# A change to a kernel

A Trainium2 kernel in raw Bass. Each change is traced through the code before it is run; then its result is given, and at the end why.

## The inputs

From the reference program:

~~~python
kernel_name = 'mk_gps_d2_gnn_r16_c71a63'
~~~

The reference program's inputs, by name, type and shape:

~~~text
x: float32 [625, 512]
src: int32 [20000]
dst: int32 [20000]
edge_weight: float32 [20000]
L0_gnn_weight: float32 [512, 512]
L0_mix_Wq: float32 [512, 512]
L0_mix_bq: float32 [512]
L0_mix_Wk: float32 [512, 512]
L0_mix_bk: float32 [512]
L0_mix_Wv: float32 [512, 512]
L0_mix_bv: float32 [512]
L0_mix_Wp: float32 [512, 512]
L0_mix_bp: float32 [512]
L0_ffn_ln1_g: float32 [512]
L0_ffn_ln1_b: float32 [512]
L0_ffn_Wq: float32 [512, 512]
L0_ffn_bq: float32 [512]
L0_ffn_Wk: float32 [512, 512]
L0_ffn_bk: float32 [512]
L0_ffn_Wv: float32 [512, 512]
L0_ffn_bv: float32 [512]
L0_ffn_Wo: float32 [512, 512]
L0_ffn_bo: float32 [512]
L0_ffn_gate_W: float32 [512, 8]
L0_ffn_gate_b: float32 [8]
L0_ffn_W1: float32 [8, 512, 2048]
L0_ffn_b1: float32 [8, 2048]
L0_ffn_W2: float32 [8, 2048, 512]
L0_ffn_b2: float32 [8, 512]
L1_gnn_Wq: float32 [2, 512, 512]
L1_gnn_bq: float32 [2, 512]
L1_gnn_Wk: float32 [2, 512, 512]
L1_gnn_Wv: float32 [2, 512, 512]
L1_gnn_Wo: float32 [2, 512, 512]
L1_gnn_bo: float32 [2, 512]
L1_gnn_W1: float32 [2, 128, 512]
L1_gnn_b1: float32 [2, 128]
L1_gnn_W2: float32 [2, 512, 128]
L1_gnn_b2: float32 [2, 512]
L1_gnn_g1: float32 [2, 512]
L1_gnn_beta1: float32 [2, 512]
L1_gnn_g2: float32 [2, 512]
L1_gnn_beta2: float32 [2, 512]
L1_gnn_ln_g: float32 [512]
L1_gnn_ln_b: float32 [512]
L1_mix_qkv_weight: float32 [1536, 512]
L1_mix_proj_weight: float32 [512, 512]
L1_mix_proj_bias: float32 [512]
L1_ffn_Wg: float32 [512, 8]
L1_ffn_W1: float32 [8, 512, 128]
L1_ffn_b1: float32 [8, 128]
L1_ffn_W2: float32 [8, 128, 512]
L1_ffn_b2: float32 [8, 512]
~~~

## The kernel

This version passes the check below. Parts that the changes do not touch are left out, as marked.

~~~python
from contextlib import ExitStack
import concourse.bass as bass
from concourse import mybir
F32 = mybir.dt.float32
BF16 = mybir.dt.bfloat16
FP16 = mybir.dt.float16
I32 = mybir.dt.int32
U32 = mybir.dt.uint32
F32R = mybir.dt.float32r
ALU = mybir.AluOpType
ACT = mybir.ActivationFunctionType
AX = mybir.AxisListType.X
N = 625
D = 512
P = 128
KC = D // P
NC = 5
# ... lines 18 to 25 stand in the diff
TT = 64
MAXT = (N + EX * (TT - 1)) // TT
KT = -(-N // TT)
F1 = 128
HD = 64
# ... lines 31 to 38 stand in the diff
COLS = {}
_n = 0
for _name, _w in [("mix_bq", 4), ("ln1_g", 4), ("ln1_b", 4), ("ffn_bq", 4), ("ffn_bk", 4)] + [
        (f"{v}{l}", w) for l in range(2) for v, w in
# ... lines 43 to 45 left out
    _n += _w
NCOL = _n
ROWS = {n: i for i, n in enumerate(
    ["mix_bk", "mix_bv", "mix_bp", "ffn_bv", "ffn_bo", "ln1_g", "ln1_b", "ln_g", "ln_b", "proj_b"])}
# ... lines 50 to 57 stand in the diff
    ("wo1", 8, "v"), ("nv", 5, "a"), ("ffa1", 2, "a"), ("ffb1", 8, "v"), ("nkv", 4, "v"), ("gN", 5, "a"),
    ("no", 10, "v"), ("noT", 5, "a"),
    ("np", 5, "v"), ("zT", 5, "a"), ("gate1", 1, "v"), ("h1a", 4, "v"), ("pb", 4, "a"), ("h1b", 12, "v"),
    ("o1", 5, "v"),
]
UNIT = []
FIRST = {}
COUNT = {s: k for s, k, _ in STAGES}
for _s, _k, _e in STAGES:
    FIRST[_s] = len(UNIT)
    UNIT += [_e[i % len(_e)] for i in range(_k)]
def freed_count(engine, unit):
    return sum(e == engine for e in UNIT[:unit + 1])
def build(nc, ins, out):
    ctx = ExitStack()
    with ctx:
        def sem(name):
            return ctx.enter_context(nc.semaphore(name))
        def sb(name, shape, dt=F32):
            return ctx.enter_context(nc.sbuf_tensor(name, shape, dt))
        xres = sb("xres", [NP, NC, D])
        cnt_adj = sb("cnt_adj", [NP, NC, N])
        ident = sb("ident", [P, P])
        cols = sb("cols", [P, NCOL])
        rows = sb("rows", [NP, len(ROWS), D])
        gate_b = sb("gate_b", [NP, EX])
        onesf = sb("onesf", [P, P])
        upper = sb("upper", [NP, NP])
        twos = sb("twos", [EX, NP])
        b2rows = sb("b2rows", [EX, D])
        gateW = sb("gateW", [P, KC * EX + WMIN])
        gateW1 = sb("gateW1", [P, KC * EX + WMIN])
        ffW1 = sb("ffW1", [P, KC, F1])
# ... lines 91 to 102 stand in the diff
            for d in dims:
                n *= d
            v = arena[0:p, off:off + n]
            if len(dims) == 2:
                return v.rearrange("p (a b) -> p a b", b=dims[1])
            if len(dims) == 3:
                return v.rearrange("p (a b c) -> p a b c", b=dims[1], c=dims[2])
            return v
        o_ring = 8192
        o_T = o_ring + 2 * KC * D
        o_N = o_T + 3 * KC * N
        o_A = o_N + 3 * NC * D
        o_M = o_A + 8500
# ... lines 116 to 125 stand in the diff
                n *= d
# ... lines 127 to 133 stand in the diff
                return v.rearrange("p (a b) -> p a b", b=dims[1])
# ... lines 135 to 151 stand in the diff
        kt = [at(o_A + (2 + i) * N, P, N) for i in range(2)]
        o_v = o_A + 4 * N
        vv = [at(o_v + i * NC * P, NP, NC, P) for i in range(2)]
        o_s = o_v + 2 * NC * P
        Sx = [[at(o_s + (2 * u + h) * N, NP, N) for h in range(2)] for u in range(3)]
        o_p = o_s + 6 * N
        PT = at(o_p, NP, 2 * NC, 2 * NP)
# ... lines 159 to 165 stand in the diff
        Q2 = at(o_N + NC * D, P, KC, N)
        N4 = at(o_M, NP, NC, D)
        hid = at(o_A, P, N)
        GN = at(o_A + 3000, NP, NC, D)
        EW1 = [at(0, P, KC, FF), at(o_ring + 8192, P, KC, FF)]
        EW2 = [at(o_ring, P, FC, D), at(o_ring + 16384, P, FC, D)]
        o_E = o_ring + 3 * 8192
        xs = at(o_E, TT, D)
        xsT = at(o_E + 1024, P, KC, TT)
        hT = at(o_E + 1280, P, FC, TT)
        hs = at(o_E + 2304, P, FF // 2)
        ys = at(o_E + 3328, P, D // 2)
        eb2 = [at(o_E + 3584 + i * D // 2, P, D // 2) for i in range(2)]
        assert o_E + 3584 + D <= AR
        yg = at(o_N, NP, NC, D)
        l1W1 = at(0, P, KC, EX * F1)
        l1W2 = at(4096, P, EX, D)
        oa[0] = o_A
        pbl = take(NP, 2, NC, P)
        PB = take(P, 2, N)
        hb = take(P, 4, 320)
        h1T = at(o_T + KC * N, P, EX, N)
        psum = ctx.enter_context(nc.psum_tensor("psum", [P, 8 * 512], F32))
        def bank(b, p, w, off=0):
            return psum[0:p, 512 * b + off:512 * b + off + w]
        xs_dram = nc.dram_tensor("token_rows", [(MAXT + 2) * TT, D], F32, kind="Internal").ap()
        ys_dram = nc.dram_tensor("expert_rows", [MAXT * TT, D], F32, kind="Internal").ap()
        unit_full, freed_a, freed_v = sem("unit_full"), sem("freed_a"), sem("freed_v")
        ld_edges, ld_x, ld_const = sem("ld_edges"), sem("ld_x"), sem("ld_const")
# ... lines 195 to 213 stand in the diff
                "wq", "wk", "wv", "proj", "qk", "vc", "tail", "score", "max", "exp", "sum", "prob", "pT", "pTc",
                "av", "ctx")})
        gates_ready, slots_ready, scattered, zero_rows = (
            sem("gates_ready"), sem("slots_ready"), sem("scattered"), sem("zero_rows"))
        gathered = [sem(f"gathered{c}") for c in range(NC)]
        M = {n: sem(f"moe_{n}") for n in (
            "first0", "first1", "second0", "second1", "xs", "xsT", "xsTv", "h", "hs", "hT", "ha", "y", "yv",
            "st", "done")}
        p_top, pb_l = sem("p_top"), sem("pb_l")
        gl_in, gl_out = sem("gl_in"), sem("gl_out")
        h_in, h_g = sem("h_in"), sem("h_g")
        l1w, b2w = sem("l1w"), sem("b2w")
        x_done, stored = sem("x_done"), sem("stored")
        def full(eng, stage, i):
            eng.wait_ge(unit_full, FIRST[stage] + i % COUNT[stage] + 1)
        def stage_out(eng, stage, upto=None):
            last = FIRST[stage] + (COUNT[stage] if upto is None else upto) - 1
            for e, s in (("a", freed_a), ("v", freed_v)):
                if e in UNIT[FIRST[stage]:last + 1]:
                    eng.wait_ge(s, freed_count(e, last))
        def unit_bank(stage, i):
            return (FIRST[stage] + i) % 8
# ... lines 236 to 242 left out
        def _(sp):
            sp.dma_start(srci, ins["src"]).then_inc(ld_edges, 16)
            sp.dma_start(dsti, ins["dst"]).then_inc(ld_edges, 16)
            sp.dma_start(wgt, ins["edge_w"]).then_inc(ld_edges, 16)
            sp.dma_start(xres[:], ins["x"]).then_inc(ld_x, 16)
# ... lines 248 to 253 stand in the diff
            sp.dma_start(gateW[:, 0:KC * EX], ins["gateW"]).then_inc(ld_const, 16)
            sp.dma_start(gateW1[:, 0:KC * EX], ins["gateW1"]).then_inc(ld_const, 16)
            def ring_load(n):
                full(sp, RING[n - 2][1], -1)
                sp.dma_start(ring[n % 2], ins[RING[n][0]]).then_inc(ld_ring[n % 2], 16)
            def attention_loads(a, name, between=lambda: None):
# ... lines 260 to 265 left out
                    if i:
                        sp.wait_ge(s["proj"], 6 * (i - 1) + 6)
                    sp.dma_start(aw[:, 2:3], ins[name][i][:, 2:3]).then_inc(s["wv"], 16)
                load(0)
# ... lines 270 to 282 stand in the diff
            def second_weights(buf, expert):
                sp.dma_start(EW2[buf], ins["moeW2"][expert]).then_inc(M[f"second{buf}"], 16)
                for q in range(2):
# ... lines 286 to 288 left out
            full(sp, "ao", -1)
            second_weights(0, 0)
            full(sp, "gate0", -1)
# ... lines 292 to 295 left out
            with sp.Fori(0, EX // 2 - 1) as i:
                for buf in range(2):
                    end = sp.value_load(tiles[0:1, 1, bass.ds(i * 2 + (buf + 1), 1)], min_val=1, max_val=MAXT)
                    sp.wait_ge(M["h"], end * 2)
                    first_weights(buf, i * 2 + (buf + 2))
                    sp.wait_ge(M["yv"], end + 1)
# ... lines 302 to 317 left out
            full(sp, "ffb0", -1)
            ff_loads(1)
            stage_out(sp, "ffa0")
            stage_out(sp, "ffb0")
            attention_loads(2, "att2")
            for n in range(11, 12):
                ring_load(n)
            sp.wait_ge(x_done, NC)
            sp.dma_start(out, xres[:]).then_inc(stored, 16)
# ... lines 327 to 358 stand in the diff
                full(pool, "tT", c)
                pool.tensor_tensor(N3[:, c, :], N3[:, c, :], row("ln1_g"), ALU.mult).then_inc(token_rows, 1)
            for c in range(NC):
                pool.wait_ge(token_rows, c + 1)
                pool.tensor_tensor(N3[:, c, :], N3[:, c, :], row("ln1_b"), ALU.add).then_inc(token_rows, 1)
            pool.wait_ge(token_rows, 2 * NC)
            pool.wait_ge(zero_rows, 16 * (2 * MAXT + 1))
            pool.wait_ge(M["st"], 16)
# ... lines 367 to 376 left out
            with pool.Fori(0, total_tiles) as g:
                pool.wait_ge(M["xsT"], g + 2)
                pool.dma_start(xs, xs_dram[bass.ds((g + 2) * TT, TT), :]).then_inc(M["xs"], 16)
                pool.wait_ge(M["yv"], g + 2)
                for q in range(2):
                    pool.dma_start(ys_dram[bass.ds(g * TT, TT), q * (D // 2):(q + 1) * (D // 2)],
                                   ys[q * TT:(q + 1) * TT, :]).then_inc(M["st"], 16)
            pool.wait_ge(M["st"], total_tiles * 32 + 16)
            pool.wait_ge(M["xs"], total_tiles * 16 + 32)
            pool.wait_ge(M["yv"], total_tiles + 1)
            pool.nop().then_inc(M["done"], 1)
            for c in range(NC):
                pool.indirect_dma_start(
                    out=yg[:, c, :], out_offset=None, in_=ys_dram,
                    in_offset=bass.IndirectOffsetOnAxis(ap=idx[:, c:c + 1], axis=0)).then_inc(gathered[c], 16)
            pool.wait_ge(ln_out, 4 * NC)
            for n, name in enumerate(["ln_b", "proj_b"]):
                for c in range(NC):
                    if n:
                        pool.wait_ge(x_biased, c + 1)
                    pool.tensor_tensor(xres[:, c, :], xres[:, c, :], row(name), ALU.add).then_inc(x_biased, 1)
# ... lines 398 to 400 left out
        def _(pe):
            def take_bank(stage, i):
                n = FIRST[stage] + i
                if n >= 8:
                    e = UNIT[n - 8]
                    pe.wait_ge(freed_a if e == "a" else freed_v, freed_count(e, n - 8))
                return n % 8
            def rows_to_cols(stage, src, ready):
                for c in range(NC):
# ... lines 410 to 413 left out
                    mm.then_inc(unit_full, 1)
            def ring_ready(n):
                pe.wait_ge(ld_ring[n % 2], 16 * (n // 2 + 1))
            def product_rows(stage, srcT, n):
                ring_ready(n)
                for c in range(NC):
                    b = take_bank(stage, c)
                    for k in range(KC):
# ... lines 422 to 487 stand in the diff
                for m in range(KC):
                    b = take_bank(stage, m)
                    for c in range(NC):
                        pe.matmul(bank(b, P, P), kr[:, c, m * P:(m + 1) * P], vr[:, c, m * P:(m + 1) * P],
                                  start=(c == 0), stop=(c == NC - 1))
                    for c in range(NC):
                        mm = pe.matmul(bank(b, P, WMIN, P), kr[:, c, m * P:(m + 1) * P], onesf[0:NP, 0:WMIN],
                                       start=(c == 0), stop=(c == NC - 1))
                    mm.then_inc(unit_full, 1)
            def query_products(stage, qT, w):
                for c in range(NC):
                    for h in range(2):
# ... lines 500 to 503 left out
                        mm.then_inc(unit_full, 1)
# ... lines 505 to 515 left out
            def attention(a, srcT):
# ... lines 517 to 560 left out
                def turned(u):
# ... lines 562 to 635 left out
            with pe.Fori(0, EX // 2) as i:
                for par in range(2):
                    k = pe.value_load(tiles[0:1, 0, bass.ds(i * 2 + par, 1)], min_val=1, max_val=KT)
                    b0 = pe.value_load(tiles[0:1, 1, bass.ds(i * 2 + par, 1)], min_val=0, max_val=MAXT - 1)
# ... lines 640 to 722 left out
            for w in range(2):
                for h in range(2):
# ... lines 725 to 728 left out
                    mm.then_inc(unit_full, 1)
            hidden("h1b", COUNT["h1a"])
            for c in range(NC):
# ... lines 732 to 738 left out
                pe.matmul(bank(b, NP, D), twos[:], b2rows[:], start=False, stop=True).then_inc(unit_full, 1)
        @block.scalar
        def _(act):
            def chunk_view(b):
                return bank(b, P, KC * NP).rearrange("p (k n) -> p k n", k=KC)
            def cols_out(stage, dst):
                for c in range(NC):
                    full(act, stage, c)
                    act.activation(dst[:, :, c * NP:(c + 1) * NP], chunk_view(unit_bank(stage, c)),
                                   ACT.Copy).then_inc(freed_a, 1)
            def rows_out(stage, dst, func=ACT.Copy):
                for c in range(NC):
                    full(act, stage, c)
                    act.activation(dst[:, c, :], bank(unit_bank(stage, c), NP, D), func).then_inc(freed_a, 1)
            def deviation(n):
# ... lines 754 to 791 stand in the diff
            def attention(a, bk):
                s = A[a]
                def projected(i, n):
                    act.wait_ge(s["proj"], 6 * i + n + 1)
                    o, w = HALF[n // 2]
                    src = bank(6 + n % 2, P, w)
                    if n in (0, 3):
                        act.activation(qt[i % 2][:, o:o + w], src, ACT.Identity, bias=nbq[:, i + a * KC:i + a * KC + 1],
                                       scale=-ASCALE).then_inc(s["qk"], 1)
                    elif bk:
                        act.activation(kt[i % 2][:, o:o + w], src, ACT.Identity, bias=col(bk, i)).then_inc(s["qk"], 1)
                    else:
                        act.activation(kt[i % 2][:, o:o + w], src, ACT.Copy).then_inc(s["qk"], 1)
# ... lines 805 to 810 left out
                def turned_out(u):
                    if u >= 2:
                        act.wait_ge(s["av"], u - 1)
                    for h in range(2):
                        act.wait_ge(s["pT"], 3 * u + h + 1)
                        act.activation(PT[:, u % 2 * NC:u % 2 * NC + 4, h * NP:(h + 1) * NP],
                                       bank(3 + h, NP, 4 * NP).rearrange("p (j n) -> p j n", j=4),
                                       ACT.Copy).then_inc(s["pTc"], 1)
                    act.wait_ge(s["pT"], 3 * u + 3)
                    act.activation(PT[:, u % 2 * NC + 4, :], bank(5, NP, 2 * NP), ACT.Copy).then_inc(s["pTc"], 1)
# ... lines 821 to 849 left out
            with act.Fori(0, EX) as e:
                k = act.value_load(tiles[0:1, 0, bass.ds(e, 1)], min_val=1, max_val=KT)
                b0 = act.value_load(tiles[0:1, 1, bass.ds(e, 1)], min_val=0, max_val=MAXT - 1)
                with act.Fori(0, k) as j:
                    g = b0 + j
                    act.wait_ge(M["y"], g + 1)
                    for b in range(2):
                        act.wait_ge(M["hT"], g * 2 + b + 1)
                        for j4 in range(4):
                            for q in range(2):
                                f = q * (FC // 2) + b * 4 + j4
                                done = act.activation(hT[:, f, :], bank(2 + b, P, TT, P * j4 + TT * q),
# ... lines 862 to 894 left out
            for w in range(2):
                for h, (o, n) in enumerate([(0, 4 * NP), (4 * NP, NP)]):
                    full(act, "pb", 2 * w + h)
                    act.activation(PB[:, w, o:o + n], bank(unit_bank("pb", 2 * w + h), P, n), ACT.Copy).then_inc(freed_a, 1)
# ... lines 899 to 905 left out
        def _(ve):
            done = [0]
            def link(ins_):
                done[0] += 1
                ins_.then_inc(dve, 1)
                ve.wait_ge(dve, done[0])
            def chunk_stats(src, c):
                return ve.bn_stats(small[0:NP, 6 * c:6 * c + 6], src[:, c, :])
            def layer_norm(n, src, dst, stats=True):
# ... lines 915 to 921 left out
                mv = small[0:NP, 50:60].rearrange("p (c t) -> p c t", t=2)
                ve.tensor_scalar(small[0:NP, 30:35], mv[:, :, 1], EPS, None, ALU.add).then_inc(ln_var, 1)
                ve.wait_ge(ln_sd, n + 1)
                link(ve.reciprocal(small[0:NP, 60:65], small[0:NP, 40:45]))
                for c in range(NC):
                    i_ = ve.tensor_scalar(dst[:, c, :], src[:, c, :], mv[:, c, 0:1], small[0:NP, 60 + c:61 + c],
# ... lines 928 to 992 stand in the diff
                o, w = HALF[h]
                full(ve, "mq", n)
                b = unit_bank("mq", n)
                ve.tensor_scalar(fm[:, 0, 0:w], bank(b, P, w), col("mix_bq", m), 0.0, ALU.add, ALU.min).then_inc(fm_min, 1)
                link(ve.tensor_scalar(fm[:, 2, 0:w], bank(b, P, w), col("mix_bq", m), 1.0, ALU.add, ALU.add))
                ve.wait_ge(fm_exp, n + 1)
# ... lines 999 to 1004 stand in the diff
                ve.tensor_scalar(fm[0:NP, 0, :], fm[0:NP, 2, :], 0.0, None, ALU.min).then_inc(fm_min, 1)
                ve.wait_ge(fm_exp, 8 + c + 1)
                ve.scalar_tensor_tensor(N1[:, c, :], fm[0:NP, 2, :], 1.0, fm[0:NP, 1, :], ALU.add,
                                        ALU.max).then_inc(freed_v, 1)
                ve.wait_ge(freed_v, freed_count("v", FIRST["mk"] + c))
            for c in range(NC):
                full(ve, "mv", c)
                ve.tensor_tensor(N3[:, c, :], bank(unit_bank("mv", c), NP, D), row("mix_bv"), ALU.add).then_inc(freed_v, 1)
            def diagonal_blocks(stage, hd, turn):
                ve.wait_ge(bd_zero, turn)
                for m in range(KC):
# ... lines 1016 to 1021 left out
                    i_.then_inc(freed_v, 1)
# ... lines 1023 to 1189 left out
            with ve.Fori(0, EX // 2) as i:
                for par in range(2):
                    k = ve.value_load(tiles[0:1, 0, bass.ds(i * 2 + par, 1)], min_val=1, max_val=KT)
                    b0 = ve.value_load(tiles[0:1, 1, bass.ds(i * 2 + par, 1)], min_val=0, max_val=MAXT - 1)
# ... lines 1194 to 1209 left out
            def batch_norm(n, g, beta):
# ... lines 1211 to 1217 left out
                mv = small[:, 460:468].rearrange("p (m t) -> p m t", t=2)
# ... lines 1219 to 1337 left out
~~~

## The check

Each version is built for the chip and then run in the instruction-level simulator with its race detector on. The run must end, and the outputs must be finite and agree with the reference within bounds. A version can fail by a data race, a semaphore race, a deadlock, NaN or inf, wrong values, a read of memory that it has not written, or a refusal by the build. The simulator fills memory that was never written with NaN and refuses most reads of bytes that still belong to an earlier tile.

## Change 1, to the kernel above

~~~diff
--- before.py
+++ after.py
@@ -18,8 +18,11 @@
 NP = N // NC
 EDGES = 20000
 ET = EDGES // NP
-GT = 4
-EG = ET // GT
+GT = 3
+TP = ET + GT - 1
+DW = 32
+NW = -(-N // DW)
+SW = N + GT
 EX = 8
 FF = 2048
 FC = FF // P
@@ -31,8 +34,6 @@
 PAIRS = D // (2 * HD)
 ASCALE = HD ** -0.5
 HALF = [(0, 312), (312, 313)]
-EVEN = [(0, 312), (312, 314)]
-WIDE = [(0, 512), (512, 113)]
 WMIN = 64
 NO_EDGE = 1.0e30
 EPS = 1e-5
@@ -50,8 +51,8 @@
 RING = [("gnnW", "hp"), ("mixWq", "mq"), ("mixWk", "mk"), ("mixWv", "mv"), ("mixWp", "mp"), ("ffnWo", "ao"),
         ("gnnWo0", "wo0"), ("m1k", "nk"), ("m1q", "nq"), ("gnnWo1", "wo1"), ("m1v", "nv"), ("m1p", "np")]
 STAGES = [
-    ("xnT0", 5, "a"), ("hp", 5, "a"), ("WT", 10, "av"), ("agg", 5, "v"),
-    ("mq", 8, "v"), ("mk", 5, "v"), ("mv", 5, "v"), ("mkv", 4, "v"), ("mo", 10, "v"), ("moT", 5, "a"),
+    ("xnT0", 5, "a"), ("hp", 5, "a"), ("mq", 8, "v"), ("cntR", 10, "v"), ("agg", 5, "v"),
+    ("mk", 5, "v"), ("mv", 5, "v"), ("mkv", 4, "v"), ("mo", 10, "v"), ("moT", 5, "a"),
     ("mp", 5, "v"), ("yT", 5, "a"), ("ao", 5, "v"), ("tT", 5, "a"), ("gate0", 1, "v"), ("rank", 1, "v"),
     ("xnT1", 5, "a"),
     ("wo0", 8, "v"), ("nk", 5, "a"), ("ffa0", 2, "a"), ("ffb0", 8, "v"), ("nq", 8, "a"),
@@ -91,12 +92,9 @@
         ffW2 = sb("ffW2", [P, D])
         small = sb("small", [P, 688])
         idx = sb("idx", [NP, NC], U32)
-        bounds = sb("bounds", [1, 2, EX], I32)
         tiles = sb("tiles", [1, 3, EX], I32)
-        AR = 8192 + 30901
-        with nc.sbuf_tensor("one_dst", [NP, GT, 3, P], F32R) as one_dst_r, \
-                nc.sbuf_tensor("one_src", [NP, GT, N + 1], F32R) as one_src_r:
-            pass
+        EW1_SIZE = KC * FF
+        AR = EW1_SIZE + 30901
         arena = sb("arena", [P, AR])
         def at(off, p, *dims):
             n = 1
@@ -116,10 +114,14 @@
         ring = [at(o_ring + i * KC * D, P, KC, D) for i in range(2)]
         T1, T2, T3 = [at(o_T + i * KC * N, P, KC, N) for i in range(3)]
         N1, N2, N3 = [at(o_N + i * NC * D, NP, NC, D) for i in range(3)]
-        Wrows = at(o_M, NP, NC, N)
-        assert o_M + NC * N <= AR
-        WT = at(o_T + KC * N, NP, NC, N)
-        oa = [o_A]
+        WT = at(o_N + 2 * NC * D, NP, NC, N)
+        o_D = o_N + 2 * NC * D + NC * N + 3
+        assert o_D + TP * 2 * DW <= AR
+        hot_dst = arena[0:NP, o_D:o_D + TP * 2 * DW].bitcast(BF16)
+        hot_dst4 = hot_dst.rearrange("p (t v d) -> p t v d", v=4, d=DW)
+        o_cnt = EW1_SIZE - NC * N
+        cntT = at(o_cnt, NP, NC, N)
+        oa = [0]
         def take(p, *dims, dt=F32):
             n = 1
             for d in dims:
@@ -127,7 +129,7 @@
             w = n if dt in (F32, I32) else (n + 1) // 2
             v = arena[0:p, oa[0]:oa[0] + w]
             oa[0] += w
-            assert oa[0] <= o_M
+            assert oa[0] <= AR
             if dt != F32:
                 v = v.bitcast(dt)[:, 0:n]
             if len(dims) == 2:
@@ -135,17 +137,27 @@
             if len(dims) == 3:
                 return v.rearrange("p (a b c) -> p a b c", b=dims[1], c=dims[2])
             return v
+        one_src = take(NP, GT, SW, dt=BF16)
         srci, dsti = take(NP, ET, dt=I32), take(NP, ET, dt=I32)
         wgt = take(NP, ET)
-        srcf, dstf, dstr = take(NP, ET), take(NP, ET), take(NP, NC, ET)
-        wpart = take(NP, 2, ET)
-        ind, ind2 = take(NP, NC, ET), take(NP, NC, ET)
-        iota_src, iota_dst = take(NP, N + 1, dt=FP16), take(NP, NP + 1, dt=BF16)
+        win_i, low_i = take(NP, ET, dt=I32), take(NP, ET, dt=I32)
+        win, srcf, key = take(NP, ET), take(NP, ET), take(NP, TP)
+        w_hi, w_mid, w_rest = take(NP, ET), take(NP, ET), take(NP, ET)
+        low = take(NP, TP, dt=FP16)
+        w_part = take(NP, 3, TP, dt=BF16)
+        iota_src, iota_dst = take(NP, SW + 1, dt=FP16), take(NP, DW, dt=FP16)
+        iota_w = take(ET // 2, NW)
+        iota_t = take(NW, 2, ET)
         zero_bf = take(NP, P, dt=BF16)
         zero_rows_sb = take(TT, D)
-        iota_g = take(1, 2, EG)
-        g_cnt, g_a, g_b = [take(1, NC, EG) for i in range(3)]
-        g_lo, g_hi, g_n = [take(1, NC) for i in range(3)]
+        t_lo, t_hi = take(ET // 2, 2), take(ET // 2, 2)
+        t_in = take(ET // 2, 2, NW)
+        w_scan = take(NW, ET)
+        w_end = take(NW, 8)
+        w_cols = take(NW, 3)
+        n_i = take(NW, 2, dt=I32)
+        bounds = take(1, 3, WMIN, dt=I32)
+        assert oa[0] <= o_cnt
         aw = at(AR - 3 * KC * P, P, 3, KC * P).rearrange("p w (k n) -> p w k n", n=P)
         oa[0] = o_A
         qt = [at(o_A + i * N, P, N) for i in range(2)]
@@ -159,7 +171,7 @@
         assert o_p + 4 * NC * NP <= AR - 3 * KC * P
         lnc = [at(o_M + i * N, NP, N) for i in range(2)]
         zero_col = ident[0:NP, P - 1:P]
-        oa[0] = o_A
+        oa[0] = o_A + 640
         fm = take(P, 4, D)
         bd = take(P, KC, 132)
         mz = take(NP, 2, 8)
@@ -195,19 +207,20 @@
         ld_ring = [sem(f"ld_ring{i}") for i in range(2)]
         ld_ff = sem("ld_ff")
         consts = sem("consts")
-        dve, actc = sem("dve"), sem("actc")
+        dve = sem("dve")
         ln_var, ln_sd, ln_out = sem("ln_var"), sem("ln_sd"), sem("ln_out")
         bn_var, bn_sd, bn_out = sem("bn_var"), sem("bn_sd"), sem("bn_out")
-        range_full, range_ready, chunk_ind = sem("range_full"), sem("range_ready"), sem("chunk_ind")
-        hot_ready = [sem(f"hot_ready{c}") for c in range(NC)]
-        hot_free = [sem(f"hot_free{c}") for c in range(NC)]
-        hot_plain = [sem(f"hot_plain{c}") for c in range(NC)]
-        hot_scaled = [sem(f"hot_scaled{c}") for c in range(NC)]
-        adj_full, adj_out = sem("adj_full"), sem("adj_out")
+        win_ready, win_turned = sem("win_ready"), sem("win_turned")
+        range_in, range_turned = sem("range_in"), sem("range_turned")
+        range_cols, range_rows, range_ready = sem("range_cols"), sem("range_rows"), sem("range_ready")
+        dst_one, dst_parts = sem("dst_one"), sem("dst_parts")
+        hot_ready, hot_free = sem("hot_ready"), sem("hot_free")
+        win_full, wt_out, cnt_out = sem("win_full"), sem("wt_out"), sem("cnt_out")
         fm_min, fm_exp = sem("fm_min"), sem("fm_exp")
         bd_zero = sem("bd_zero")
         token_rows, x_biased = sem("token_rows"), sem("x_biased")
-        mask_max, mask_ln, nbq_ready = sem("mask_max"), sem("mask_ln"), sem("nbq_ready")
+        mask_max, mask_ln, mask_out = sem("mask_max"), sem("mask_ln"), sem("mask_out")
+        nbq_ready = sem("nbq_ready")
         A = []
         for a in range(3):
             A.append({n: sem(f"att{a}_{n}") for n in (
@@ -248,6 +261,7 @@
             sp.dma_start(ring[0], ins["gnnW"]).then_inc(ld_ring[0], 16)
             sp.dma_start(ring[1], ins["mixWq"]).then_inc(ld_ring[1], 16)
             sp.dma_start(cols[:], ins["cols"]).then_inc(ld_const, 16)
+            sp.wait_ge(ld_x, 16)
             sp.dma_start(rows[:], ins["rows"].partition_broadcast(NP)).then_inc(ld_const, 16)
             sp.dma_start(gate_b[:], ins["gate_b"].partition_broadcast(NP)).then_inc(ld_const, 16)
             sp.dma_start(b2rows[:], ins["l1_b2"]).then_inc(ld_const, 16)
@@ -270,13 +284,16 @@
                 between()
                 for i in range(1, PAIRS):
                     load(i)
-            sp.wait_ge(adj_full, NC)
+            full(sp, "cntR", -1)
+            stage_out(sp, "cntR")
+            sp.wait_ge(zero_rows, 16 * (2 * MAXT + 1))
+            sp.wait_ge(M["st"], 16)
             sp.dma_start(EW1[0], ins["moeW1"][0]).then_inc(M["first0"], 16)
             for n in range(2, 6):
                 ring_load(n)
-            full(sp, "WT", -1)
-            sp.wait_ge(zero_rows, 16 * (2 * MAXT + 1))
-            sp.wait_ge(M["st"], 16)
+            full(sp, "cntR", -1)
+            sp.wait_ge(mask_ln, NC)
+            sp.wait_ge(mask_out, NC)
             attention_loads(0, "att0")
             def first_weights(buf, expert):
                 sp.dma_start(EW1[buf], ins["moeW1"][expert]).then_inc(M[f"first{buf}"], 16)
@@ -327,32 +344,38 @@
             sp.wait_ge(stored, 16)
         @block.gpsimd
         def _(pool):
-            pool.iota(iota_src[:, :], [[1, N + 1]], base=0, channel_multiplier=0,
-                      allow_small_or_imprecise_dtypes=True).then_inc(consts, 1)
-            pool.iota(iota_dst[:, 0:NP], [[1, NP]], base=0, channel_multiplier=0,
-                      allow_small_or_imprecise_dtypes=True).then_inc(consts, 1)
-            pool.iota(iota_g[:, 0, :], [[1, EG]], base=1, channel_multiplier=0,
-                      allow_small_or_imprecise_dtypes=True).then_inc(consts, 1)
-            pool.iota(iota_g[:, 1, :], [[-1, EG]], base=EG, channel_multiplier=0,
-                      allow_small_or_imprecise_dtypes=True).then_inc(consts, 1)
+            pool.memset(ident[:], 0.0).then_inc(consts, 1)
             pool.memset(onesf[:], 1.0).then_inc(consts, 1)
-            pool.memset(zero_bf, 0.0).then_inc(consts, 1)
-            pool.memset(twos[:], 2.0).then_inc(consts, 1)
-            pool.memset(ident[:], 0.0).then_inc(consts, 1)
-            pool.memset(zero_rows_sb, 0.0).then_inc(consts, 1)
-            pool.memset(gateW[:, KC * EX:], 0.0).then_inc(consts, 1)
-            pool.memset(gateW1[:, KC * EX:], 0.0).then_inc(consts, 1)
-            pool.wait_ge(consts, 11)
+            pool.wait_ge(consts, 2)
             pool.affine_select(out=ident[:], in_=ident[:], compare_op=ALU.not_equal, fill=1.0, base=0,
                                pattern=[[-1, P]], channel_multiplier=1).then_inc(consts, 1)
             pool.affine_select(out=upper[:], in_=onesf[0:NP, 0:NP], compare_op=ALU.is_gt, fill=0.0, base=0,
                                pattern=[[1, NP]], channel_multiplier=-1).then_inc(consts, 1)
+            pool.iota(iota_w[:, :], [[1, NW]], base=0, channel_multiplier=0,
+                      allow_small_or_imprecise_dtypes=True).then_inc(consts, 1)
+            pool.iota(iota_t[:, 0, :], [[1, ET]], base=1, channel_multiplier=0,
+                      allow_small_or_imprecise_dtypes=True).then_inc(consts, 1)
+            pool.iota(iota_t[:, 1, :], [[-1, ET]], base=ET, channel_multiplier=0,
+                      allow_small_or_imprecise_dtypes=True).then_inc(consts, 1)
+            pool.iota(iota_dst[:, :], [[1, DW]], base=0, channel_multiplier=0,
+                      allow_small_or_imprecise_dtypes=True).then_inc(consts, 1)
+            pool.iota(iota_src[:, :], [[1, SW + 1]], base=0, channel_multiplier=0,
+                      allow_small_or_imprecise_dtypes=True).then_inc(consts, 1)
+            pool.memset(zero_bf, 0.0).then_inc(consts, 1)
+            pool.memset(twos[:], 2.0).then_inc(consts, 1)
+            pool.memset(gateW[:, KC * EX:], 0.0).then_inc(consts, 1)
+            pool.memset(gateW1[:, KC * EX:], 0.0).then_inc(consts, 1)
+            pool.memset(zero_rows_sb, 0.0).then_inc(consts, 1)
+            pool.wait_ge(dst_one, 1)
+            pool.tensor_tensor(hot_dst4[:, :, 2, :], hot_dst4[:, :, 3, :],
+                               w_part[:, 2, :].unsqueeze(2).to_broadcast([NP, TP, DW]), ALU.mult).then_inc(dst_parts, 1)
+            pool.wait_ge(consts, 14)
             for t in range(MAXT + 2):
                 pool.dma_start(xs_dram[t * TT:(t + 1) * TT, :], zero_rows_sb).then_inc(
                     zero_rows if t <= MAXT else M["st"], 16)
                 if t < MAXT:
                     pool.dma_start(ys_dram[t * TT:(t + 1) * TT, :], zero_rows_sb).then_inc(zero_rows, 16)
-            pool.wait_ge(adj_out, 4 * NC)
+            pool.wait_ge(win_full, NW)
             pool.memset(bd[:, :, :], 0.0).then_inc(bd_zero, 1)
             pool.wait_ge(ld_const, 16 * 6)
             for c in range(NC):
@@ -422,66 +445,88 @@
                         mm = pe.matmul(bank(b, NP, D), srcT[:, k, c * NP:(c + 1) * NP], ring[n % 2][:, k, :],
                                        start=(k == 0), stop=(k == KC - 1))
                     mm.then_inc(unit_full, 1)
-            def product_cols(stage, srcT, n):
+            def product_cols(stage, srcT, n, also=lambda unit: None):
                 ring_ready(n)
                 for m in range(KC):
                     for h, (o, w) in enumerate(HALF):
                         b = take_bank(stage, 2 * m + h)
+                        also(FIRST[stage] + 2 * m + h)
                         for k in range(KC):
                             mm = pe.matmul(bank(b, P, w), ring[n % 2][:, k, m * P:(m + 1) * P],
                                            srcT[:, k, o:o + w], start=(k == 0), stop=(k == KC - 1))
                         mm.then_inc(unit_full, 1)
-            pe.wait_ge(consts, 13)
-            pe.wait_ge(chunk_ind, 1)
-            for h in range(2):
-                pe.matmul(bank(h, 1, 400), onesf[0:NP, 0:1],
-                          ind2.rearrange("p c t -> p (c t)")[:, 400 * h:400 * h + 400],
-                          start=True, stop=True).then_inc(range_full, 1)
+            pe.wait_ge(consts, 14)
+            pe.wait_ge(win_ready, 1)
+            for s in range(2):
+                mm = pe.transpose(bank(7, ET // 2, NP, NP * s), win[:, s * (ET // 2):(s + 1) * (ET // 2)],
+                                  ident[0:NP, 0:NP])
+            mm.then_inc(win_turned, 1)
+            pe.wait_ge(range_in, 1)
+            for s in range(2):
+                mm = pe.transpose(bank(6, NW, ET // 2, (ET // 2) * s), t_in[:, s, :], ident[0:ET // 2, 0:ET // 2])
+            mm.then_inc(range_turned, 1)
+            pe.wait_ge(range_cols, 1)
+            for v, spread in enumerate((ident, ident, upper)):
+                mm = pe.matmul(bank(5, 1, WMIN, WMIN * v), w_cols[:, min(v, 1):min(v, 1) + 1], spread[0:NW, 0:WMIN],
+                               start=True, stop=True)
+            mm.then_inc(range_rows, 1)
             pe.wait_ge(range_ready, 1)
-            for c in range(NC):
-                k = pe.value_load(bounds[0:1, 1, c:c + 1], min_val=1, max_val=EG)
-                b0 = 4 * (c % 2)
-                if c >= 2:
-                    pe.wait_ge(adj_out, 4 * (c - 1))
-                for q in range(4):
-                    w = EVEN[q % 2][1]
-                    mm = pe.matmul(bank(b0 + q, NP, w), zero_bf[:, 0:NP], iota_src[:, 0:w],
-                                   start=True, stop=False, skip_group_check=True)
-                    mm.then_inc(hot_free[c], 1)
-                with pe.Fori(0, k) as j:
-                    for s in range(GT):
-                        pe.wait_ge(hot_ready[c], j * GT + s + 1)
-                        pe.wait_ge(hot_scaled[c], j * GT + s + 1)
-                        for v in range(3):
-                            for h, (o, w) in enumerate(EVEN):
-                                mm = pe.matmul(bank(b0 + (2 if v == 2 else 0) + h, NP, w), one_dst_r[:, s, v, 0:NP],
-                                               one_src_r[:, s, o:o + w], start=False, stop=False,
-                                               skip_group_check=True)
-                        mm.then_inc(hot_free[c], 1)
-                for q in range(4):
-                    w = EVEN[q % 2][1]
-                    mm = pe.matmul(bank(b0 + q, NP, w), zero_bf[:, 0:NP], iota_src[:, 0:w],
-                                   start=False, stop=True, skip_group_check=True)
-                mm.then_inc(adj_full, 1)
-            pe.wait_ge(adj_out, 4 * NC)
             rows_to_cols("xnT0", N1, lambda c: pe.wait_ge(ln_out, c + 1))
             stage_out(pe, "xnT0")
             product_rows("hp", T1, 0)
-            for s in range(NC):
-                for h in range(2):
-                    b = take_bank("WT", 2 * s + h)
-                    for c in (range(4) if h == 0 else [4]):
-                        mm = pe.transpose(bank(b, NP, NP, NP * (c % 4)), Wrows[:, c, s * NP:(s + 1) * NP],
-                                          ident[0:NP, 0:NP])
-                    mm.then_inc(unit_full, 1)
-            stage_out(pe, "WT")
+            def tile_range(w):
+                return (pe.value_load(bounds[0:1, 0, w:w + 1], min_val=0, max_val=ET - 1),
+                        pe.value_load(bounds[0:1, 1, w:w + 1], min_val=1, max_val=-(-ET // GT)),
+                        pe.value_load(bounds[0:1, 2, w:w + 1], min_val=0, max_val=NW * -(-ET // GT)))
+            def window_banks(w):
+                return 512 * (2 * (w % 4))
+            pe.wait_ge(dst_one, 1)
+            pe.wait_ge(dst_parts, 3)
+            stage_out(pe, "hp")
+            ahead = tile_range(0)
+            for w in range(NW):
+                first, k, before = ahead
+                o = window_banks(w)
+                if w >= 4:
+                    pe.wait_ge(cnt_out, w - 3)
+                for q in range(2):
+                    mm = pe.matmul(psum[:, o + 512 * q:o + 512 * q + WMIN], zero_bf[:, :], iota_src[:, 0:WMIN],
+                                   start=True, stop=False, skip_group_check=True)
+                if w == 0:
+                    mm.then_inc(hot_free, GT)
+                if w + 1 < NW:
+                    ahead = tile_range(w + 1)
+                with pe.Fori(0, k) as j:
+                    for s in range(GT):
+                        e = nc.s_assert_within(first + j * GT + s, 0, TP - 1,
+                                               skip_runtime_bounds_check_because="a window's tiles end below TP")
+                        pe.wait_ge(hot_ready, (before + j) * GT + s + 1)
+                        for c in range(NC):
+                            mm = pe.matmul(psum[:, o + c * P:o + (c + 1) * P], one_src[:, s, c * NP:c * NP + P],
+                                           hot_dst[:, bass.ds(e * P, P)], start=False, stop=False,
+                                           skip_group_check=True)
+                        mm.then_inc(hot_free, 1)
+                for q in range(2):
+                    mm = pe.matmul(psum[:, o + 512 * q:o + 512 * q + WMIN], zero_bf[:, :], iota_src[:, 0:WMIN],
+                                   start=False, stop=True, skip_group_check=True)
+                mm.then_inc(win_full, 1)
+            def window_out(unit):
+                w = NW - 4 + (unit % 8) // 2
+                pe.wait_ge(cnt_out, w + 1)
+            product_cols("mq", T1, 1, window_out)
+            for c in range(NC):
+                b = take_bank("cntR", 2 * c)
+                take_bank("cntR", 2 * c + 1)
+                for s in range(NC):
+                    mm = pe.transpose(psum[0:NP, 512 * b + 12 + NP * s:512 * b + 12 + NP * (s + 1)],
+                                      cntT[:, s, c * NP:(c + 1) * NP], ident[0:NP, 0:NP])
+                mm.then_inc(unit_full, 2)
             for c in range(NC):
                 b = take_bank("agg", c)
                 for s in range(NC):
                     mm = pe.matmul(bank(b, NP, D), WT[:, s, c * NP:(c + 1) * NP], N2[:, s, :],
                                    start=(s == 0), stop=(s == NC - 1))
                 mm.then_inc(unit_full, 1)
-            product_cols("mq", T1, 1)
             product_rows("mk", T1, 2)
             product_rows("mv", T1, 3)
             def key_values(stage, kr, vr):
@@ -754,38 +799,24 @@
                 act.wait_ge(ln_var, n + 1)
                 act.activation(small[0:NP, 40:45], small[0:NP, 30:35], ACT.Sqrt).then_inc(ln_sd, 1)
             deviation(0)
-            act.wait_ge(range_ready, 1)
-            for c in range(NC):
-                first = act.value_load(bounds[0:1, 0, c:c + 1], min_val=0, max_val=EG - 1)
-                k = act.value_load(bounds[0:1, 1, c:c + 1], min_val=1, max_val=EG)
-                with act.Fori(0, k) as j:
-                    g = nc.s_assert_within(first + j, 0, EG - 1,
-                                           skip_runtime_bounds_check_because="a chunk's groups end below EG")
-                    for s in range(GT):
-                        act.wait_ge(hot_plain[c], j * GT + s + 1)
-                        e = bass.ds(g * GT + s, 1)
-                        for v in range(2):
-                            done = act.activation(one_dst_r[:, s, v, 0:NP], one_dst_r[:, s, 2, 0:NP], ACT.Copy,
-                                                  scale=wpart[:, v, e])
-                        done.then_inc(hot_scaled[c], 1)
-                act.wait_ge(adj_full, c + 1)
-                b0 = 4 * (c % 2)
-                for q in range(4):
-                    o, w = HALF[q % 2]
-                    dst = (Wrows if q < 2 else cnt_adj)[:, c, o:o + w]
-                    act.activation(dst, bank(b0 + q, NP, w), ACT.Copy).then_inc(adj_out, 1)
             cols_out("xnT0", T1)
             rows_out("hp", N2)
-            for s in range(NC):
-                full(act, "WT", 2 * s)
-                act.activation(WT[:, s, 0:4 * NP], bank(unit_bank("WT", 2 * s), NP, 4 * NP), ACT.Copy).then_inc(freed_a, 1)
+            for w in range(NW):
+                act.wait_ge(wt_out, w + 1)
+                o, n = 512 * (2 * (w % 4)), min(DW, N - DW * w)
+                act.activation(cntT[:, :, DW * w:DW * w + n],
+                               psum[0:NP, o:o + NC * P].rearrange("p (c v d) -> p c v d", v=4, d=DW)[:, :, 3, 0:n],
+                               ACT.Copy).then_inc(cnt_out, 1)
+            def feature_exps(units):
+                for n in units:
+                    act.wait_ge(fm_min, n + 1)
+                    p, w = (P, HALF[n % 2][1]) if n < 8 else (NP, D)
+                    act.activation(fm[0:p, 1, 0:w], fm[0:p, 0, 0:w], ACT.Exp).then_inc(fm_exp, 1)
+            feature_exps(range(8))
             for c in range(NC):
                 act.wait_ge(mask_max, c + 1)
                 act.activation(lnc[c % 2], lnc[c % 2], ACT.Ln).then_inc(mask_ln, 1)
-            for n in range(8 + NC):
-                act.wait_ge(fm_min, n + 1)
-                p, w = (P, HALF[n % 2][1]) if n < 8 else (NP, D)
-                act.activation(fm[0:p, 1, 0:w], fm[0:p, 0, 0:w], ACT.Exp).then_inc(fm_exp, 1)
+            feature_exps(range(8, 8 + NC))
             cols_out("moT", T3)
             deviation(1)
             cols_out("yT", T1)
@@ -928,65 +959,79 @@
                                           ALU.subtract, ALU.mult)
                     i_.then_inc(ln_out, 1)
             ve.wait_ge(ld_edges, 48)
-            link(ve.tensor_copy(srcf, srci))
-            link(ve.tensor_copy(dstf, dsti))
-            for c in range(NC):
-                link(ve.tensor_scalar(dstr[:, c, :], dstf, float(-NP * c), None, ALU.add))
-            link(ve.tensor_scalar(ind, dstr, 0.0, None, ALU.is_ge))
-            ve.scalar_tensor_tensor(ind2, dstr, float(NP), ind, ALU.is_lt, ALU.mult).then_inc(chunk_ind, 1)
-            link(ve.tensor_scalar(wpart[:, 0].bitcast(I32), wgt.bitcast(I32), -4096, None, ALU.bitwise_and))
-            link(ve.tensor_tensor(wpart[:, 1], wgt, wpart[:, 0], ALU.subtract))
+            ve.tensor_scalar(low_i, dsti, DW - 1, None, ALU.bitwise_and)
+            ve.tensor_copy(srcf, srci)
+            ve.tensor_scalar(w_hi.bitcast(I32), wgt.bitcast(I32), -65536, None, ALU.bitwise_and)
+            ve.memset(key[:, ET:TP], -1.0)
+            ve.memset(low[:, ET:TP], 0.0)
+            ve.memset(w_part[:, :, ET:TP], 0.0)
+            link(ve.tensor_scalar(win_i, dsti, DW.bit_length() - 1, None, ALU.logical_shift_right))
+            ve.tensor_copy(win, win_i).then_inc(win_ready, 1)
+            ve.wait_ge(win_ready, 1)
+            ve.tensor_copy(low[:, 0:ET], low_i)
+            ve.tensor_copy(w_part[:, 0, 0:ET], w_hi)
+            ve.scalar_tensor_tensor(key[:, 0:ET], win, 1024.0, srcf, ALU.mult, ALU.add)
+            link(ve.tensor_tensor(w_rest, wgt, w_hi, ALU.subtract))
+            link(ve.tensor_scalar(w_mid.bitcast(I32), w_rest.bitcast(I32), -65536, None, ALU.bitwise_and))
+            ve.tensor_copy(w_part[:, 1, 0:ET], w_mid)
+            ve.tensor_tensor(w_part[:, 2, 0:ET], w_rest, w_mid, ALU.subtract)
+            ve.wait_ge(consts, 14)
+            ve.wait_ge(win_turned, 1)
+            turned = bank(7, ET // 2, 2 * NP).rearrange("p (s n) -> p s n", s=2)
+            ve.tensor_reduce(t_lo, turned, AX, ALU.min)
+            link(ve.tensor_reduce(t_hi, turned, AX, ALU.max))
+            for s in range(2):
+                i_ = ve.tensor_scalar(t_in[:, s, :], iota_w, t_lo[:, s:s + 1], None, ALU.is_ge)
+            link(i_)
+            for s in range(2):
+                i_ = ve.scalar_tensor_tensor(t_in[:, s, :], iota_w, t_hi[:, s:s + 1], t_in[:, s, :], ALU.is_le, ALU.mult)
+            i_.then_inc(range_in, 1)
+            ve.tensor_tensor(hot_dst4[:, :, 3, :], low.unsqueeze(2).to_broadcast([NP, TP, DW]),
+                             iota_dst.unsqueeze(1).to_broadcast([NP, TP, DW]), ALU.is_equal).then_inc(dst_one, 1)
+            ve.wait_ge(range_turned, 1)
+            for v in range(2):
+                link(ve.tensor_tensor(w_scan, bank(6, NW, ET), iota_t[:, v, :], ALU.mult))
+                link(ve.tensor_reduce(w_end[:, v:v + 1], w_scan, AX, ALU.max))
+            link(ve.tensor_scalar(w_end[:, 2:3], w_end[:, 1:2], -1.0, float(ET), ALU.mult, ALU.add))
+            link(ve.tensor_scalar(w_cols[:, 0:1], w_end[:, 2:3], float(ET - 1), None, ALU.min))
+            link(ve.tensor_tensor(w_end[:, 3:4], w_end[:, 0:1], w_cols[:, 0:1], ALU.subtract))
+            link(ve.tensor_scalar(w_end[:, 4:5], w_end[:, 3:4], 1.0, float(GT - 1), ALU.max, ALU.add))
+            link(ve.tensor_scalar(n_i[:, 0:1], w_end[:, 4:5], float(65536 // GT + 1), None, ALU.mult))
+            link(ve.tensor_scalar(n_i[:, 1:2], n_i[:, 0:1], 16, None, ALU.logical_shift_right))
+            ve.tensor_copy(w_cols[:, 1:2], n_i[:, 1:2]).then_inc(range_cols, 1)
+            ve.wait_ge(range_rows, 1)
+            ve.tensor_copy(bounds, bank(5, 1, 3 * WMIN).rearrange("p (v w) -> p v w", v=3)).then_inc(range_ready, 1)
             ve.wait_ge(ld_x, 16)
             layer_norm(0, xres, N1)
-            ve.wait_ge(range_full, 2)
-            ve.wait_ge(consts, 13)
-            flat = g_cnt.rearrange("p c g -> p (c g)")
-            for h in range(2):
-                w = NC * EG // 2
-                link(ve.tensor_reduce(flat[:, w * h:w * h + w],
-                                      bank(h, 1, 400).rearrange("p (g t) -> p g t", t=GT), AX, ALU.add))
-            link(ve.tensor_scalar(g_cnt, g_cnt, 0.5, None, ALU.is_gt))
-            ve.tensor_tensor(g_a, g_cnt, iota_g[:, 0, :].unsqueeze(1).to_broadcast([1, NC, EG]), ALU.mult)
-            link(ve.tensor_tensor(g_b, g_cnt, iota_g[:, 1, :].unsqueeze(1).to_broadcast([1, NC, EG]), ALU.mult))
-            ve.tensor_reduce(g_hi, g_a, AX, ALU.max)
-            link(ve.tensor_reduce(g_lo, g_b, AX, ALU.max))
-            link(ve.tensor_scalar(g_n, g_lo, -1.0, float(EG), ALU.mult, ALU.add))
-            link(ve.tensor_scalar(g_lo, g_n, float(EG - 1), None, ALU.min))
-            link(ve.tensor_tensor(g_n, g_hi, g_lo, ALU.subtract))
-            link(ve.tensor_scalar(g_hi, g_n, 1.0, None, ALU.max))
-            link(ve.tensor_copy(bounds[:, 0, 0:NC], g_lo))
-            ve.tensor_copy(bounds[:, 1, 0:NC], g_hi).then_inc(range_ready, 1)
+            ve.wait_ge(dst_one, 1)
+            for v in range(2):
+                ve.tensor_tensor(hot_dst4[:, :, v, :], hot_dst4[:, :, 3, :],
+                                 w_part[:, v, :].unsqueeze(2).to_broadcast([NP, TP, DW]), ALU.mult).then_inc(dst_parts, 1)
+            def tile_range(w):
+                return (ve.value_load(bounds[0:1, 0, w:w + 1], min_val=0, max_val=ET - 1),
+                        ve.value_load(bounds[0:1, 1, w:w + 1], min_val=1, max_val=-(-ET // GT)),
+                        ve.value_load(bounds[0:1, 2, w:w + 1], min_val=0, max_val=NW * -(-ET // GT)))
+            def window_sums(w):
+                ve.wait_ge(win_full, w + 1)
+                o, n = 512 * (2 * (w % 4)), min(DW, N - DW * w)
+                parts = psum[0:NP, o:o + NC * P].rearrange("p (c v d) -> p c d v", v=4, d=DW)
+                ve.tensor_reduce(WT[:, :, DW * w:DW * w + n], parts[:, :, 0:n, 0:3], AX, ALU.add).then_inc(wt_out, 1)
             ve.wait_ge(range_ready, 1)
-            for c in range(NC):
-                first = ve.value_load(bounds[0:1, 0, c:c + 1], min_val=0, max_val=EG - 1)
-                k = ve.value_load(bounds[0:1, 1, c:c + 1], min_val=1, max_val=EG)
+            ahead = tile_range(0)
+            for w in range(NW):
+                first, k, before = ahead
+                if w + 1 < NW:
+                    ahead = tile_range(w + 1)
                 with ve.Fori(0, k) as j:
-                    g = nc.s_assert_within(first + j, 0, EG - 1,
-                                           skip_runtime_bounds_check_because="a chunk's groups end below EG")
                     for s in range(GT):
-                        ve.wait_ge(hot_free[c], j * GT + s + 1)
-                        e = bass.ds(g * GT + s, 1)
-                        ve.tensor_scalar(one_dst_r[:, s, 2, 0:NP], iota_dst[:, 0:NP], dstr[:, c, e], None,
-                                         ALU.is_equal).then_inc(hot_plain[c], 1)
-                        ve.tensor_scalar(one_src_r[:, s, :], iota_src[:, :], srcf[:, e], None,
-                                         ALU.is_equal).then_inc(hot_ready[c], 1)
-            for s in range(NC):
-                full(ve, "WT", 2 * s + 1)
-                ve.tensor_copy(WT[:, s, 4 * NP:N], bank(unit_bank("WT", 2 * s + 1), NP, NP)).then_inc(freed_v, 1)
-            def mask_count(c):
-                ve.tensor_scalar(lnc[c % 2], cnt_adj[:, c, :], 1.0, None, ALU.max).then_inc(mask_max, 1)
-            mask_count(0)
-            for c in range(NC):
-                if c + 1 < NC:
-                    mask_count(c + 1)
-                link(ve.tensor_scalar(cnt_adj[:, c, :], cnt_adj[:, c, :], 0.5, NO_EDGE, ALU.is_lt, ALU.mult))
-                ve.wait_ge(mask_ln, c + 1)
-                link(ve.tensor_tensor(cnt_adj[:, c, :], cnt_adj[:, c, :], lnc[c % 2], ALU.subtract))
-            for c in range(NC):
-                full(ve, "agg", c)
-                i_ = ve.scalar_tensor_tensor(xres[:, c, :], bank(unit_bank("agg", c), NP, D), 0.0, xres[:, c, :],
-                                             ALU.max, ALU.add)
-                i_.then_inc(freed_v, 1)
+                        e = nc.s_assert_within(first + j * GT + s, 0, TP - 1,
+                                               skip_runtime_bounds_check_because="a window's tiles end below TP")
+                        ve.wait_ge(hot_free, (before + j) * GT + s + 1)
+                        ve.tensor_scalar(one_src[:, s, :], iota_src[:, 0:SW], float(1024 * w), key[:, bass.ds(e, 1)],
+                                         ALU.add, ALU.is_equal).then_inc(hot_ready, 1)
+                if w:
+                    window_sums(w - 1)
+            window_sums(NW - 1)
             ve.wait_ge(ld_const, 16 * 6)
             for n in range(8):
                 m, h = divmod(n, 2)
@@ -999,6 +1044,25 @@
                 i_ = ve.tensor_tensor(T2[:, m, o:o + w], fm[:, 2, 0:w], fm[:, 1, 0:w], ALU.max)
                 i_.then_inc(freed_v, 1)
                 ve.wait_ge(freed_v, freed_count("v", FIRST["mq"] + n))
+            def mask_count(c):
+                full(ve, "cntR", 2 * c + 1)
+                o = 512 * unit_bank("cntR", 2 * c) + 12
+                ve.tensor_scalar(lnc[c % 2], psum[0:NP, o:o + N], 1.0, None, ALU.max).then_inc(mask_max, 1)
+                ve.tensor_scalar(cnt_adj[:, c, :], psum[0:NP, o:o + N], 0.5, NO_EDGE, ALU.is_lt,
+                                 ALU.mult).then_inc(freed_v, 2)
+            mask_count(0)
+            for c in range(NC):
+                if c + 1 < NC:
+                    mask_count(c + 1)
+                ve.wait_ge(mask_ln, c + 1)
+                ve.wait_ge(freed_v, freed_count("v", FIRST["cntR"] + 2 * c + 1))
+                ve.tensor_tensor(cnt_adj[:, c, :], cnt_adj[:, c, :], lnc[c % 2], ALU.subtract).then_inc(mask_out, 1)
+                ve.wait_ge(mask_out, c + 1)
+            for c in range(NC):
+                full(ve, "agg", c)
+                i_ = ve.scalar_tensor_tensor(xres[:, c, :], bank(unit_bank("agg", c), NP, D), 0.0, xres[:, c, :],
+                                             ALU.max, ALU.add)
+                i_.then_inc(freed_v, 1)
             for c in range(NC):
                 full(ve, "mk", c)
                 link(ve.tensor_tensor(fm[0:NP, 2, :], bank(unit_bank("mk", c), NP, D), row("mix_bk"), ALU.add))
~~~

### Trace

1. Hunks in order.
- Constants: `GT` 4→3, `TP`=162, `DW`=32, `NW`=20, `SW`=628. `EVEN` and `WIDE` go.
- `STAGES`: `WT` goes, `cntR` (10, v) comes, and `mq` moves before `agg`.
- Arena: `WT`, `hot_dst`, `cntT` are placed. Edge scratch starts at 0, and `fm`, `bd`, `mz` start at `o_A + 640`.
- Semaphores: adjacency names are replaced by `win_*`, `range_*`, `dst_*`, `hot_*`, `wt_out`, `cnt_out`, `mask_out`.
- SP: gates of the `EW1[0]` and attention loads change.
- Pool: constants are reordered, and one product is added.
- PE: window ranges, 20 windows, `mq`, `cntR`.
- ScalarE: `cntT` copies and split exponentials.
- VectorE: weight split, ranges, `one_src`, sums, masks.

2. Low scratch. `one_src` takes 942 words, then the running ends are 1422 (`wgt`), 2224 (`key`), 2704, 3028 (`w_part`), 3359 (`iota_dst`), 3699 (`iota_t`), 4275 (`zero_rows_sb`), 4684 (`bounds`). `o_cnt` = 8192−3125 = 5067, so the assertion holds.

3. High scratch. `o_T`=12288, `o_N`=19788, `o_A`=27468, `o_M`=35968, `AR`=39093. `WT` is 24908..28033. `hot_dst` is 28036..38404, below `AR`. `N2` ends at 24908, exactly where `WT` begins.

4. Constants: 2 memsets, 2 `affine_select`, 5 iotas and 5 memsets make 14. `consts` ≥ 2 can only be met by the first two, and all three 14-waits are right.

5. Ranges. A present window has first = lo and count c = hi+1−lo. `(c+2)*21846 >> 16` gives ceil(c/3), and 162·21846 = 3.54 million stays exact in fp32. The last tile is at most hi+2 = 161 = `TP`−1. An absent window gives first 159, k 1, tiles 159..161. `upper` keeps j > p, so row 2 is the exclusive prefix. These three matmuls share bank 5 on disjoint columns and do not accumulate across each other.

6. Are the split and the one-hot exact? Truncation to the upper 16 bits gives three parts of at most 8 significant bits, which bf16 holds. `key` = 1024·window + source, and padding is −1, which never equals iota + 1024w. The slice `c*NP + P` reaches 628 = `SW`. Each link completes before its result is read on VectorE, and `dst_one` comes after the third part.

7. Do the ring counts stall? The first window grants `hot_free` 3. VectorE waits 1, 2, 3 for group 0, then 4 after PE's first tile. At group `before+j` the slot wait is 3(before+j)+s+1, which means the same slot's last reader has completed. `hot_ready` uses the same number. Increments of 2 and 3 on compute instructions are new; the Trainium skill's overview of constraints says compute semaphores increment by 1, so a refusal is a small risk, though nothing printed shows one being made.

8. Windows use banks 0,1 / 2,3 / 4,5 / 6,7. Window 4 waits `cnt_out` 1, which follows `wt_out` 1, so both readers of banks 0,1 are done. VectorE sums window w−1 after feeding w, so PE's four-window distance is safe. The opening matmul clears each bank's bits, and the first tile overwrites the rest, as the Trainium skill's PSUM page describes. Chunk 4 lands at column 512, in the second bank. `stage_out(pe, "hp")` frees earlier use.

9. `mq` units 10..17 use banks 2..7,0,1 and `window_out` waits for windows 17,17,18,18,19,19,16,16. `cnt_out` 20 is reached before `cntR`. Its transposes start at 12, the fourth ends at 512 and the fifth is 512..637, so none crosses a bank. `freed_v` +2 matches two units. `lnc` reuse is ordered by `mask_out` and `mask_ln`.

10. SP. `EW1[0]` covers 0..8192 and now follows `cntR` evacuation, both zero-fill counts and thus the last use of all low scratch. `mk` needs ring load 2 after that, while `cntR` itself needs no ring. No cycle. The aw region 37557..39093 overlaps `hot_dst`, but `cntR` full follows all windows.

11. `fm` is now 28108..30156, `bd` 30156..30684, `mz` 30684..30700. Against `WT` (end 28033) they are clear, and against `hot_dst` VectorE and Pool wait for `win_full` 20.

12. Who else owns those bytes later? `GN = at(o_A + 3000, NP, NC, D)` was not moved: 30468..33028. Before the change `bd` ended at 27468+2048+528 = 30044 and `mz` at 30060, below 30468. After it, `bd` reaches 30684. The shared range 30468..30684 holds the tail of `bd` block 2 (30420..30552) and all of block 3 (30552..30684), plus `mz`. The new `take` assertion tests only `AR`, so the build says nothing.

13. Are both alive together? `diagonal_blocks(stage, hd, turn)` waits `bd_zero` by turn, so a second turn is implied. In the stage order the second mixer's `nkv` (v) and `no` (10, v) stand on either side of `gN` (a). `bd` filled at `nkv` would be read by PE through `no`. `gN` sits between them, is evacuated by ScalarE, and must be freed before `no` passes eight banks. By name its rows go to `GN`. The lines that write `GN` and read `bd` in that mixer are left out, so this is an inference from names, stage order and the layout.

14. If it holds, ScalarE's write of `GN` at chunk 0 (30468..30980) hits `bd` while VectorE is filling it or PE reads it for `no`. `unit_full` orders ScalarE only behind PE's `gN` product, not behind VectorE's `nkv` evacuation or `no`. No printed line changes that gate.

15. Weighing. The new edge pipeline closes on arithmetic, banks and counts. The one open place is the 640-word shift, which pushes `bd` and `mz` into the unmoved `GN`. The forecast is a data race there, found before the wrong values it would also give. The remaining doubt is whether the unseen second mixer really keeps `bd` live across the write of `GN`.

Verdict before the run: it fails with a data race (chance of passing: 42 in 100).

### Result

The version failed with a data race.

~~~text
RaceCondition: Single-core race (core 0)
WRITE(arena) without proper synchronization with prior op WRITE(arena) which is Pool instruction #132, but this WRITE is only synchronized with Pool instructions through #67.
Prior Instruction I-451 :  PL Memset wait:S[freed_v]>=91 out=[dt.float32@arena_set+30156:[[39093, 128], [1, 528]]] mode=Const constant=0  update:S[bd_zero]++1
Current Instruction I-7543 : ACT Activation wait:S[unit_full]>=148 out=[dt.float32@arena_set+30468:[[39093, 125], [1, 512]]] in=[dt.float32@psum_set+1536:[[4096, 125], [1, 512]], 0, 1, 0] func=ActivationFunctionType.Copy  update:S[freed_a]++1
~~~

## Trying a fix

Steps 12 to 14 found it. Pool #132, I-451, clears `bd` at 30156..30684; ScalarE's I-7543, released by `unit_full` 148, `gN` chunk 0, writes `GN` from 30468. ScalarE is synchronized only through Pool #67. A repair can make the two ranges disjoint again.

~~~diff
--- before.py
+++ after.py
@@ -179,5 +179,5 @@
         N4 = at(o_M, NP, NC, D)
         hid = at(o_A, P, N)
-        GN = at(o_A + 3000, NP, NC, D)
+        GN = at(o_A + 3240, NP, NC, D)
         EW1 = [at(0, P, KC, FF), at(o_ring + 8192, P, KC, FF)]
         EW2 = [at(o_ring, P, FC, D), at(o_ring + 16384, P, FC, D)]
~~~

`mz` ends at 30700 and `GN` now covers 30708..33268, so `fm`, `bd` and `mz` are all clear of it. The 240 added words lie in `xs` (32768..33280) and partly in `Sx[1][1]` from 33123; `GN` already overlapped `xs` and `Sx[1][0]`, whose users likely finish before `gN`. `N4` starts at 35968. The remaining risks are an unseen user of 33028..33268 and another shifted-scratch race that this one hid. Chance of passing: 84 in 100.

The patched version passed the check.

The run confirms that disjoint ranges cure the race; the patched version was not run on a chip. No ordering is added and nothing of the change is given up. `GN` gains words 33028..33268, inside `hot_dst` as well as `xs`; the forecast leaves out `hot_dst`, and does not say that the added words 33028..33123 lie in `Sx[1][0]`. Its "users likely finish before `gN`" rests partly on left-out lines. The check found no race there.

## Why change 1 failed

Writes to the same words by two engines need an ordering, or the words must be disjoint. The message gives both the missing ordering and the overlapping ranges; the code gives the reason for the overlap. Before the change `mz` ended at 30060, below `GN`, so disjoint bytes protected the pair; the shift of 640 words took that away.

A chip would likely be harmed too (not run): the Trainium skill's architecture page calls unsynced concurrent access to the same memory a real hazard, and the zeros of the clearing could land in `GN`, or rows of `GN` in `bd`.

The trace in hindsight. Step 12 decided it, by comparing the shifted `bd` with the unmoved `GN`. One slip there: "The shared range 30468..30684 holds" also "plus `mz`"; `mz` is 30684..30700, so the range shared with `GN` runs to 30700.

Step 14 named VectorE's fill and PE's read as the other party; the message names Pool's second clearing, which that step did not consider. Steps 13 and 14 rested on left-out lines. The result confirms the second turn of `bd` and the ScalarE write into `GN`. The build also accepted increments of 2 and 3 (step 7's doubt), and the patched version, which keeps them, passed.

To carry over. When a change shifts the base of a bump-allocated scratch group in an overlaid arena, recompute every buffer's end and compare it with each fixed-offset buffer alive in the same phase, including the later phases that reuse the scratch.
